# A change to a kernel

A Trainium2 kernel in raw Bass. Each change is traced through the code before it is run; then its result is given, and at the end why.

## The inputs

From the reference program:

~~~python
kernel_name = 'mk_vit_tower_d1_tok_img256_r4_bb9d0c'
~~~

The reference program's inputs, by name, type and shape:

~~~text
x: float32 [32, 64, 75, 3]
L0_tok_A: float32 [75, 75]
L0_tok_W0: float32 [3, 128]
L0_tok_b0: float32 [128]
L0_tok_g0: float32 [128]
L0_tok_be0: float32 [128]
L0_tok_m0: float32 [128]
L0_tok_v0: float32 [128]
L0_tok_W1: float32 [128, 128]
L0_tok_b1: float32 [128]
L0_tok_g1: float32 [128]
L0_tok_be1: float32 [128]
L0_tok_m1: float32 [128]
L0_tok_v1: float32 [128]
L0_tok_W2: float32 [128, 64]
L0_tok_b2: float32 [64]
L0_tok_g2: float32 [64]
L0_tok_be2: float32 [64]
L0_tok_m2: float32 [64]
L0_tok_v2: float32 [64]
L0_attn_ln1_w: float32 [64]
L0_attn_ln1_b: float32 [64]
L0_attn_in_proj_w: float32 [128, 64]
L0_attn_conv_w: float32 [64, 1, 3]
L0_attn_conv_b: float32 [64]
L0_attn_ssm_B: float32 [64, 8]
L0_attn_ssm_C: float32 [64, 8]
L0_attn_ssm_D: float32 [64]
L0_attn_out_proj_w: float32 [64, 64]
L0_attn_ln2_w: float32 [64]
L0_attn_ln2_b: float32 [64]
L0_attn_fc1_w: float32 [256, 64]
L0_attn_fc1_b: float32 [256]
L0_attn_fc2_w: float32 [64, 256]
L0_attn_fc2_b: float32 [64]
L0_ffn_ln1_w: float32 [64]
L0_ffn_ln2_w: float32 [64]
L0_ffn_wq: float32 [64, 64]
L0_ffn_wk: float32 [32, 64]
L0_ffn_wv: float32 [32, 64]
L0_ffn_wo: float32 [64, 64]
L0_ffn_router_w: float32 [8, 64]
L0_ffn_w1: float32 [8, 170, 64]
L0_ffn_w2: float32 [8, 64, 170]
L0_ffn_w3: float32 [8, 170, 64]
~~~

## The kernel

This version passes the check below. Parts that the changes do not touch are left out, as marked.

~~~python
from contextlib import ExitStack
import numpy as np
import concourse.bass as bass
from concourse import mybir
F32 = mybir.dt.float32
F32R = mybir.dt.float32r
BF16 = mybir.dt.bfloat16
ALU = mybir.AluOpType
ACT = mybir.ActivationFunctionType
AX = mybir.AxisListType
P = 128
SEQS, T, V, CIN, C1, C = 32, 64, 75, 3, 128, 64
FRAMES = SEQS * T
TILES = FRAMES // P
# ... lines 15 to 27 left out
PRODUCTS = [(0, 0), (0, 1), (0, 2), (1, 0), (1, 1), (2, 0)]
XR = len(PRODUCTS) * CIN + 3
LOADS = 16 * 3
TWO_ONES = float(np.array([0x3F803F80], np.uint32).view(np.float32)[0])
FFB = 4
NH, HD, NKV, NE = 4, 16, 2, 8
HID = int(8 / 3 * C)
NHID = NE * HID
NHB = -(-NHID // P)
MASKED = -1e30
GT = 4
# ... lines 39 to 45 stand in the diff
PIECES = 4
PARTS = 3
CHUNKS = TILES // CHUNK
MOE_BLOCKS = CHUNKS * NHB
LAG = 4
UPS = 4
LANES = 2
def tiles_of(g):
    return slice(g * GT, (g + 1) * GT)
def lane_tiles(g):
    return slice(g % LANES * GT, (g % LANES + 1) * GT)
def steps_for(g):
    return -(-(g + 1) * GT * P // SF)
FIRST_GROUP = dict(
    last_layer=6, h_tokens=9, rsqrt_0=9, h_residual=10, x_rsqrt_0=10, normalise_0=11, x_norm_0=11, turn_0=12,
    scale_0=13, mixer_in=13, copy_xc=14, silu_z=14, convolve=14, silu_xc=15, skip=15, turn_xc=16, copy_tok=17,
    running_sums=17, gate_y=18, mixer_out=19, add_mixer=20, square_1=21, rsqrt_1=21, add_x=22, normalise_1=23,
    turn_1=24, scale_1=25, fc1_a=25, gelu_a=26, fc1_b=27, gelu_b=28, fc2=29, add_mlp=30, square_2=31,
    rsqrt_2=31, x_rsqrt_2=32, normalise_2=33, x_norm_2=33, turn_2=34, scale_2=35, qk_0=35, rotate_0=36, qk_1=37,
    rotate_1=38, fold=39, keys_a=40, keys_b=40, make_values=41, copy_values=42, scores_0=42, mask_0=43,
    scores_1=44, shift_0=44, mask_1=45, exp_0=45, probs_0=46, shift_1=46, copy_p0=47, exp_1=47, probs_1=48,
    copy_p1=49, values=50, divide=51, turn_y=52, copy_y=53, project=53, add_attention=54, rsqrt_3=54,
    residual=55, scale_twice=57, turn_tokens=58, tokens_high=59, tokens_low=59, router=60, logits=61,
    router_exp=62, first=61, second=63, gates=65)
# ... lines 70 to 83 stand in the diff
    running_sums=99, gate_y=100, mixer_out=101, add_mixer=102, square_1=103, rsqrt_1=103, add_x=104,
    normalise_1=105, turn_1=106, scale_1=107, fc1_a=107, gelu_a=108, fc1_b=109, gelu_b=110, fc2=111,
    add_mlp=113, square_2=114, rsqrt_2=114, x_rsqrt_2=115, normalise_2=116, x_norm_2=116, turn_2=117,
    scale_2=118, qk_0=118, rotate_0=119, qk_1=120, rotate_1=121, fold=122, keys_a=123, keys_b=123,
    make_values=124, copy_values=125, scores_0=125, mask_0=126, scores_1=127, shift_0=127, mask_1=128,
    exp_0=128, probs_0=129, shift_1=129, copy_p0=130, exp_1=130)
THIRD_TAIL = dict(
    probs_1=0, copy_p1=1, values=2, divide=2, turn_y=4, copy_y=4, project=6, add_attention=7, rsqrt_3=7, residual=9,
    scale_twice=12, turn_tokens=14, tokens_high=14, tokens_low=15, router=17, logits=17, first=24, second=28,
    router_exp=45, gates=48)
LAST = dict(
    last_layer=1, h_tokens=1, rsqrt_0=1, h_residual=2, x_rsqrt_0=2, normalise_0=4, x_norm_0=4, turn_0=6, scale_0=6,
    mixer_in=7, copy_xc=7, convolve=7, silu_z=8, silu_xc=9, skip=9, turn_xc=10, copy_tok=10, running_sums=11, gate_y=11,
    mixer_out=13, add_mixer=13, square_1=13, rsqrt_1=13, add_x=14, normalise_1=17, turn_1=19, scale_1=19, fc1_a=20,
    fc1_b=21, gelu_a=21, gelu_b=21, fc2=25, add_mlp=24, square_2=24, rsqrt_2=24, x_rsqrt_2=25, normalise_2=28,
    x_norm_2=28, turn_2=31, scale_2=31, qk_0=32, qk_1=32, rotate_0=32, rotate_1=33, fold=35, keys_a=35, keys_b=35,
    make_values=36, copy_values=36, scores_0=38, scores_1=39, mask_0=39, mask_1=40, shift_0=41, shift_1=42, exp_0=45,
    exp_1=45, probs_0=48, probs_1=48, copy_p0=48, copy_p1=48, values=50, divide=50, turn_y=52, copy_y=52, project=53,
    add_attention=53, rsqrt_3=53, residual=54, scale_twice=56, turn_tokens=58, tokens_high=58, tokens_low=59,
    router=61, logits=61, first=67, router_exp=67, second=69, gates=71)
WRITES_BANK = ("last_layer", "turn_0", "mixer_in", "turn_xc", "running_sums", "mixer_out", "turn_1", "fc1_a", "fc1_b",
               "fc2", "turn_2", "qk_0", "qk_1", "fold", "make_values", "scores_0", "scores_1", "probs_0", "probs_1",
               "values", "turn_y", "project", "turn_tokens", "router")
# ... lines 107 to 109 left out
def last_write(g, s):
    before = [name for name in WRITES_BANK if WHEN[g][name] <= s]
    return before[-1] if before else None
# ... lines 113 to 117 left out
    return LAG + 2 if k % NHB == 0 else LAG
def tile_bank(n):
    return 4 + n % 2
def offsets(parts):
    at, out = 0, {}
    for name, n in parts:
        out[name] = (at, n)
        at += n
    return out, at
GCN_PARTS = [("at", V), ("w0", C1), ("w0_less", C1), ("w0_more", C1), ("bn0", 2 * C1), ("part", 2),
# ... lines 128 to 134 stand in the diff
              ("head", NH), ("expert", TILES * NE)]
MOE_PARTS = [("w1", NHID), ("w3", NHID), ("w2", NHB * 2 * C)]
def block_of_hidden(b):
    first, last = b * P, min((b + 1) * P, NHID) - 1
    return last - first + 1, first // HID, last // HID - first // HID + 1
GCN_AT, GCN_N = offsets(GCN_PARTS)
TAIL_AT, TAIL_N = offsets(TAIL_PARTS)
MOE_AT, MOE_N = offsets(MOE_PARTS)
def program(nc, x, gcn, tail, moe, out):
    ctx = ExitStack()
    with ctx:
        def sb(name, shape, dt=F32):
            return ctx.enter_context(nc.sbuf_tensor(name, shape, dt))
        def sem(name):
            return ctx.enter_context(nc.semaphore(name))
# ... lines 150 to 152 left out
        def g(name, rows=P):
            at, n = GCN_AT[name]
            return gcn_sb[0:rows, at:at + n]
        def w(name, r0=0, r1=P):
            at, n = TAIL_AT[name]
            return tail_sb[r0:r1, at:at + n]
        def m(name, rows=P):
            at, n = MOE_AT[name]
            return moe_sb[0:rows, at:at + n]
# ... lines 162 to 166 left out
        buf_ch = sb("buf_ch", [P, LANES, 2 * GP * 2 * NH * T])
        buf_ff = sb("buf_ff", [P, LANES, FFB, GC])
# ... lines 169 to 177 left out
        at = 2 * BLOCKS * C1
# ... lines 179 to 207 left out
        n_ch = sb("n_ch", [P, LANES, GC])
        xc_pad = sb("xc_pad", [P, LANES, 2 * GT, T + 2])
# ... lines 210 to 212 left out
        xc_ch, cv_ch, cw_ch, z_ch = (buf_ch[:, :, n * GC:(n + 1) * GC] for n in range(4))
# ... lines 214 to 216 left out
        vb = sb("vb", [P, LANES, GP * 2 * 2 * NKV * 2 * VW])
        n_twice = sb("n_twice", [P, LANES, GT, 2, C])
        f_r = sb("f_r", [P, TILES * P], F32R)
        n_s = LANES * 2 * GP * NH * T
        sm = moe_sb[:, 0:n_s].rearrange("p (l a n) -> p l a n", l=LANES, a=2)
        n_l = LANES * GT * NE
        lg, ep, oh1, oh2, tmp8 = (moe_sb[:, n_s + n * n_l:n_s + (n + 1) * n_l]
                                  .rearrange("p (j e) -> p j e", e=NE) for n in range(5))
        at = n_s + 5 * n_l
        gate = moe_sb[:, at:at + TILES * NE].rearrange("p (j e) -> p j e", e=NE)
        assert at + TILES * NE <= MOE_AT["w2"][0]
# ... lines 228 to 238 left out
        eo = buf_1[:, 0:CHUNK * NE * C].rearrange("p (t n) -> p t n", t=CHUNK)
        act_h = buf_1[:, CHUNK * NE * C:CHUNK * NE * C + UPS * CT].rearrange("p (b n) -> p b n", b=UPS)
        ps = ctx.enter_context(nc.psum_tensor("ps", [P, 8, 512], F32))
# ... lines 242 to 245 left out
        ones_ready, rows_stored = sem("ones_ready"), sem("rows_stored")
        pad_rows, idle_ready = sem("pad_rows"), sem("idle_ready")
        at_loaded, first_stored, w0_moved = sem("at_loaded"), sem("first_stored"), sem("w0_moved")
# ... lines 249 to 298 left out
        block = ctx.enter_context(nc.Block())
        def load_rows(engine, part, half):
            n, row = 3 - part, (0, 3, 5)[part] * CIN
            engine.dma_start(gxr[row:row + n * CIN, half, :],
                             gx_rows[part:part + 1, :, half * GF // 2:(half + 1) * GF // 2, :]
                             .rearrange("p c f v -> p c (f v)").to_broadcast([n, CIN, GF // 2 * V])
                             ).then_inc(rows_loaded[half], 16)
        @block.sync
        def _(sp):
            first, rest = GCN_AT[FIRST][0], GCN_AT[REST_FROM][0]
            sp.dma_start(gcn_sb[0:V, 0:first], gcn[0:V, 0:first]).then_inc(at_loaded, 16)
            sp.dma_start(gcn_sb[0:XR, first:rest], gcn[0:XR, first:rest]).then_inc(gcn_loaded, 16)
            sp.dma_start(gcn_sb[:, rest:], gcn[:, rest:]).then_inc(gcn_rest_loaded, 16)
            for j in range(GTILES):
# ... lines 313 to 319 left out
                else:
                    for half, stored_half in enumerate((first_stored, rows_stored)):
                        frames = slice(half * GF // 2, (half + 1) * GF // 2)
                        sp.dma_start(gx_rows[:, :, frames, :].rearrange("p c f v -> f (p c) v"),
                                     gx_parts[frames].rearrange("f p c v -> f (p c) v")).then_inc(stored_half, 16)
                    sp.wait_ge(ones_ready, 1)
# ... lines 326 to 330 left out
                for half in range(2):
                    if (2 * j + half) * STEPS // 2 >= NSTEP:
                        continue
                    if j == 0:
                        sp.wait_ge((first_stored, rows_stored)[half], 16)
                    if j:
                        sp.wait_ge(h1_summed, 2 * (STEPS * (j - 1) + STEPS // 2 * (half + 1)))
                    for part in range(3):
                        if (j, half, part) == (0, 0, 1):
                            continue
                        load_rows(sp, part, half)
# ... lines 342 to 344 left out
            for c in range(CHUNKS - 1):
                tiles = slice(CHUNK * c, CHUNK * (c + 1))
# ... lines 347 to 353 left out
        @block.tensor
        def _(pe):
# ... lines 356 to 360 left out
                    mm = pe.matmul(gx_ps[:, c * V:(c + 1) * V], x_tile[:, c * GF:(c + 1) * GF], g("at", V),
                                   start=True, stop=True)
# ... lines 363 to 384 left out
            def layer1(par):
                for v in range(2):
                    cols = slice(v * HALF, (v + 1) * HALF)
# ... lines 388 to 391 left out
            def keep_running(n):
                for _ in range(n):
                    pe.matmul(ps[:, 6, 0:C1], idle[:], idle[:], start=True, stop=True)
            pe.wait_ge(idle_ready, 1)
            keep_running(WARM[0])
            pe.wait_ge(at_loaded, 16)
            gx_sums(0)
            keep_running(WARM[1])
            pe.wait_ge(gcn_rest_loaded, 16)
            pe.matmul(ps[:, 0, 0:V], g("mean_v", V), g("a", V), start=True, stop=True).then_inc(mean_summed, 1)
            pe.wait_ge(w0_ready, 1)
            pe.wait_ge(first_stored, 16)
            keep_running(WARM[2])
# ... lines 405 to 410 stand in the diff
            layer0(1)
            pe.wait_ge(w1g_low, 1)
            def tile(i, steps):
                at = i * STEPS
                for s in range(steps or STEPS):
                    if not steps or s + 2 < steps:
                        if (s + 2) % (STEPS // 2) == 0:
                            j, half = divmod((s + 2) // (STEPS // 2), 2)
                            pe.wait_ge(rows_loaded[half], LOADS * (i + j + 1))
                        layer0(s + 2, at + s + 2)
                    if not steps or s + 1 < steps:
                        if steps and s + 2 == steps:
                            for half in range(2):
                                pe.wait_ge(h1_ready[half], at + s + 2)
                        mix((s + 1) % 2, 2 * (at + s))
                    else:
                        pe.wait_ge(wl_ready, 2 * PIECES)
                        for k in range(UPS // 2):
                            up(k)
                        pe.wait_ge(g_ready, 2 * (at + s + 1))
# ... lines 431 to 438 stand in the diff
                            pieces(grp, s)
            def turn_pairs(src, g, done):
                for p in range(GP):
                    j = g * GT + 2 * p
                    mm = pe.transpose(ps[:, bank_of(g), p * P:(p + 1) * P], src[:, j:j + 2, :], ident)
                mm.then_inc(done, 1)
            def last_layer(g):
                pe.wait_ge(h2w_free, 2 + steps_for(g))
                if g == 0:
                    pe.wait_ge(tail_loaded, 16)
# ... lines 449 to 459 left out
            def mixer_in(g):
                pe.wait_ge(norm_ch[g % LANES], 3 * (g // LANES) + 1)
                for n, name in enumerate(("bd_xc", "bd_z")):
                    mm = pe.matmul(ps[:, bank_of(g), n * GC:(n + 1) * GC], w(name), n_ch[:, g % LANES, :],
# ... lines 464 to 470 left out
            def running_sums(g):
# ... lines 472 to 476 left out
            def mixer_out(g):
# ... lines 478 to 482 left out
            def fc1(g, pair):
# ... lines 484 to 489 left out
                bank = (bank_of(g), other_bank(g))[pair]
                for n in range(2):
                    fb = 2 * pair + n
                    mm = pe.matmul(ps[:, bank, n * GC:(n + 1) * GC], w("bd_fc1")[:, fb * P:(fb + 1) * P],
                                   n_ch[:, g % LANES, :], start=True, stop=True)
                mm.then_inc(fc1_summed[g % LANES], 1)
            def fc2(g):
                pe.wait_ge(gelu_ready[g % LANES], FFB * (g // LANES + 1))
                for p in range(GP):
                    for fb in range(FFB):
                        mm = pe.matmul(ps[:, bank_of(g), p * P:(p + 1) * P], ff[:, g % LANES, fb, p * P:(p + 1) * P],
                                       w("bd_fc2")[:, fb * P:(fb + 1) * P],
                                       start=(fb == 0), stop=(fb == FFB - 1))
                mm.then_inc(fc2_summed[g % LANES], 1)
            def queries_keys(g, par):
                if par == 0:
                    pe.wait_ge(norm_ch[g % LANES], 3 * (g // LANES) + 3)
# ... lines 507 to 516 stand in the diff
                for par in range(2):
                    mm = pe.matmul(ps[:, bank_of(g), par * GC:(par + 1) * GC], w("fold"), qk[:, g % LANES, par, 1, :],
                                   start=True, stop=True)
                mm.then_inc(kf_summed[g % LANES], 1)
            def make_values(g):
                if other_bank(g) == bank_of(g):
                    pe.wait_ge(kb_ready[g % LANES], 2 * (g // LANES + 1))
                else:
                    pe.wait_ge(qk_ready[g % LANES], 2 * (g // LANES + 1))
                for p in range(GP):
                    for q in range(2):
                        at = p * P + q * T
                        for a in range(2):
                            mm = pe.matmul(ps[a * T:(a + 1) * T, other_bank(g), (2 * p + q) * C:(2 * p + q + 1) * C],
                                           n_ch[:, g % LANES, at:at + T], w("wv"), start=True, stop=True)
                mm.then_inc(v_summed[g % LANES], 1)
            def scores(g, par):
                bank = (bank_of(g), other_bank(g))[par]
# ... lines 535 to 542 left out
                for k in range(GP):
                    for q in range(2):
                        at = k * P + q * T
                        mm = pe.matmul(ps[q * T:(q + 1) * T, bank, k * NH * T:(k + 1) * NH * T],
                                       qk[:, g % LANES, par, 0, at:at + T],
# ... lines 548 to 550 left out
            def turn_probs(g, par):
                pe.wait_ge(exp_ready[g % LANES], 2 * (g // LANES) + par + 1)
                bank = (bank_of(g), other_bank(g))[par]
# ... lines 554 to 557 left out
                for b in range(GP * NKV):
                    mm = pe.transpose(ps[:, bank, b * P:(b + 1) * P], sm[:, g % LANES, par, b * P:(b + 1) * P], ident)
                mm.then_inc(pt_turned[g % LANES], 1)
            def values(g):
                pe.wait_ge(pt_ready[g % LANES], 2 * (g // LANES) + 2)
                for k in range(GP):
                    for par in range(2):
                        for q in range(2):
                            for kv in range(NKV):
                                at = (((k * 2 + q) * 2 + par) * NKV + kv) * 2 * VW
                                o = ((k * 2 + par) * NKV + kv) * 2 * VW
                                b = k * NKV + kv
                                mm = pe.matmul(ps[q * T:(q + 1) * T, bank_of(g), o:o + 2 * VW],
                                               sm[:, g % LANES, par, b * P + q * T:b * P + (q + 1) * T],
# ... lines 572 to 576 left out
            def project_y(g):
                pe.wait_ge(y_ch[g % LANES], g // LANES + 1)
                for p in range(GP):
                    mm = pe.matmul(ps[:, bank_of(g), p * P:(p + 1) * P], n_ch[:, g % LANES, p * P:(p + 1) * P], w("bd_wo"),
# ... lines 581 to 588 left out
            def router(g):
                pe.wait_ge(f_ready[g % LANES], g // LANES + 1)
                for k in range(GT):
                    j = g * GT + k
                    mm = pe.matmul(ps[:, bank_of(g), k * NE:(k + 1) * NE], f_r[:, j * P:(j + 1) * P].bitcast(F32),
                                   w("router"), start=True, stop=True)
                mm.then_inc(lg_summed[g % LANES], 1)
            def bank_read(g, name):
                k, n = g // LANES, g % LANES
                if name == "last_layer":
                    pe.wait_ge(h_read[n], k + 1)
                if name in ("turn_0", "turn_1", "turn_2"):
                    pe.wait_ge(norm_ch[n], 3 * k + ("turn_0", "turn_1", "turn_2").index(name) + 1)
                if name == "mixer_in":
                    pe.wait_ge(z_silu[n], k + 1)
                if name == "turn_xc":
                    pe.wait_ge(xc_tok_ready[n], k + 1)
                if name == "running_sums":
                    pe.wait_ge(yz_ready[n], k + 1)
                if name == "mixer_out":
                    pe.wait_ge(squared[n], 4 * k + 2)
                if name == "fc1_a":
                    pe.wait_ge(gelu_ready[n], FFB * k + 2)
                if name == "fc1_b":
                    pe.wait_ge(gelu_ready[n], FFB * k + 4)
                if name == "fc2":
                    pe.wait_ge(h_new_ready[n], k + 1)
                if name in ("qk_0", "qk_1"):
                    pe.wait_ge(qk_ready[n], 2 * k + ("qk_0", "qk_1").index(name) + 1)
                if name == "fold":
                    pe.wait_ge(kb_ready[n], 2 * k + 2)
                if name == "make_values":
                    pe.wait_ge(v_ready[n], 2 * k + 2)
                if name in ("scores_0", "scores_1"):
                    pe.wait_ge(s_masked[n], 2 * k + ("scores_0", "scores_1").index(name) + 1)
                if name in ("probs_0", "probs_1"):
                    pe.wait_ge(pt_ready[n], 2 * k + ("probs_0", "probs_1").index(name) + 1)
                if name == "values":
                    pe.wait_ge(y_ready[n], k + 1)
                if name == "turn_y":
                    pe.wait_ge(y_ch[n], k + 1)
                if name == "project":
                    pe.wait_ge(x4_ready[n], k + 1)
                if name == "turn_tokens":
                    pe.wait_ge(f_ready[n], k + 1)
                if name == "router":
                    pe.wait_ge(lg_ready[n], k + 1)
            def pieces(g, s):
# ... lines 637 to 647 left out
                if at["running_sums"] == s:
                    running_sums(g)
                if at["mixer_out"] == s:
                    mixer_out(g)
                if at["turn_1"] == s:
                    turn_norm(1, g)
                if at["fc1_a"] == s:
                    fc1(g, 0)
                if at["fc1_b"] == s:
                    fc1(g, 1)
                if at["fc2"] == s:
                    fc2(g)
# ... lines 660 to 665 left out
                if at["fold"] == s:
                    fold_keys(g)
                if at["make_values"] == s:
                    make_values(g)
                if at["scores_0"] == s:
# ... lines 671 to 685 left out
                if at["router"] == s:
                    router(g)
            def up(k):
                c, b = divmod(k, NHB)
                rows = block_of_hidden(b)[0]
# ... lines 691 to 693 left out
                if k >= UPS:
                    pe.wait_ge(hh_ready, k - UPS + 1)
                part = slice(b * P, b * P + rows)
                tokens = f_r[:, c * CT:(c + 1) * CT]
                for n, (hi, lo) in enumerate(((w1_h, w1_l), (w3_h, w3_l))):
                    o = ps[0:rows, k % UPS, n * CT:(n + 1) * CT]
# ... lines 700 to 702 left out
            def down(k):
                c, b = divmod(k, NHB)
                rows, e, ne = block_of_hidden(b)
# ... lines 706 to 708 left out
                for t in range(CHUNK):
# ... lines 710 to 712 left out
                    mm = pe.matmul(ps[:, tile_bank(n), e * C:(e + ne) * C], hh[0:rows, b, t * P:(t + 1) * P],
                                   m("w2", rows)[:, b * 2 * C:(b * 2 + ne) * C], start=(b == 0),
# ... lines 715 to 721 left out
            for j in range(MOE_BLOCKS + LAG):
                if UPS // 2 <= j < MOE_BLOCKS:
                    up(j)
                while done < MOE_BLOCKS and done + down_lag(done) <= j:
# ... lines 726 to 729 left out
        @block.scalar
        def _(act):
# ... lines 732 to 748 left out
                act.activation(split(h2[:, par, :], 2), h2_ps, ACT.Relu, bias=c1[:, 0:1],
                               scale=bn_t[:, 1, C1:C1 + 1]).then_inc(h2_ready, 1)
            guesses = [0]
            def rsqrt_guess(t):
                guesses[0] += 1
                act.wait_ge(inverse_ready, guesses[0])
                act.activation(t, t, ACT.Sqrt).then_inc(guess_ready, 1)
            act.dma_start(x_tile[:], x[0:V, :]).then_inc(x_loaded, 16)
            act.wait_ge(idle_ready, 1)
            act.activation(idle_root[:], idle[:, 0:1], ACT.Sqrt)
# ... lines 759 to 770 stand in the diff
            act.wait_ge(bn1_ready, 1)
            def tile(i, steps):
                at = i * STEPS
                for s in range(steps or STEPS):
                    if not steps or s + 2 < steps:
                        h1_relu(at + s + 2, s % 2)
                    if not steps or s + 1 < steps:
                        g_copy(at + s + 1, (s + 1) % 2)
# ... lines 779 to 785 stand in the diff
                        act.wait_ge(rows_stored, 16 * (i + s // STEPS + 1))
                        gx_copy(i + s // STEPS + 1)
            def silu(k):
                rows = block_of_hidden(k % NHB)[0]
                act.wait_ge(e_summed, k + 1)
                act.activation(act_h[0:rows, k % UPS, :], ps[0:rows, k % UPS, 0:CT], ACT.Silu).then_inc(silu_ready, 1)
            def norm_scale(n, g, scale, bias=None):
                act.wait_ge(norm_turned[g % LANES], 3 * (g // LANES) + n + 1)
                if bias is None:
                    act.activation(n_ch[:, g % LANES, :], ps[:, bank_of(g), 0:GC], ACT.Copy,
                                   scale=scale).then_inc(norm_ch[g % LANES], 1)
                else:
                    act.activation(n_ch[:, g % LANES, :], ps[:, bank_of(g), 0:GC], ACT.Identity, bias=bias,
                                   scale=scale).then_inc(norm_ch[g % LANES], 1)
            def copy_xc(g):
                act.wait_ge(xz_summed[g % LANES], g // LANES + 1)
                act.activation(xc_pad[:, g % LANES, 0:GT, 2:T + 2],
                               ps[:, bank_of(g), 0:GC].rearrange("p (q t) -> p q t", t=T),
                               ACT.Copy).then_inc(xc_copied[g % LANES], 1)
            def silu_z(g):
                act.wait_ge(xz_summed[g % LANES], g // LANES + 1)
                act.activation(z_ch[:, g % LANES, :], ps[:, bank_of(g), GC:2 * GC],
# ... lines 808 to 815 left out
            def copy_xc_tok(g):
                act.wait_ge(xc_turned[g % LANES], g // LANES + 1)
                act.activation(xc_tok[:, g % LANES, :, :].rearrange("p a b -> p (a b)"), ps[:, bank_of(g), 0:GC],
                               ACT.Copy).then_inc(xc_tok_ready[g % LANES], 1)
            def gelu(g, pair):
                act.wait_ge(fc1_summed[g % LANES], 2 * (g // LANES) + pair + 1)
                bank = (bank_of(g), other_bank(g))[pair]
                for n in range(2):
                    fb = 2 * pair + n
                    act.activation(ff[:, g % LANES, fb, :], ps[:, bank, n * GC:(n + 1) * GC], ACT.Gelu,
                                   bias=w("fc1_b")[:, fb:fb + 1]).then_inc(gelu_ready[g % LANES], 1)
# ... lines 827 to 832 left out
            def copy_values(g):
                act.wait_ge(v_summed[g % LANES], g // LANES + 1)
                spread = vb[:, g % LANES, :].rearrange("p (n e v) -> p n e v", e=2, v=VW)
                for a in range(2):
                    rows = slice(a * T, (a + 1) * T)
                    act.activation(spread[rows, :, a, 0:HD],
                                   ps[rows, other_bank(g), 0:GP * 2 * C].rearrange("p (n v) -> p n v", v=HD),
                                   ACT.Copy).then_inc(v_ready[g % LANES], 1)
            def exponents(g, par):
                act.wait_ge(s_shifted[g % LANES], 2 * (g // LANES) + par + 1)
                s = sm[:, g % LANES, par, :]
                act.activation(s, s, ACT.Exp, scale=HD ** -0.5).then_inc(exp_ready[g % LANES], 1)
# ... lines 845 to 848 left out
            def y_copy(g):
                act.wait_ge(y_turned[g % LANES], g // LANES + 1)
                act.activation(n_ch[:, g % LANES, :], ps[:, bank_of(g), 0:GC], ACT.Copy).then_inc(y_ch[g % LANES], 1)
# ... lines 852 to 855 left out
            def router_exp(g):
                act.wait_ge(lg_ready[g % LANES], g // LANES + 1)
                act.activation(ep[:, lane_tiles(g), :], lg[:, lane_tiles(g), :], ACT.Exp).then_inc(lexp_ready[g % LANES], 1)
            def pieces(g, s):
# ... lines 860 to 876 left out
                if at["scale_1"] == s:
                    norm_scale(1, g, w("ln2_w"), w("ln2_b"))
                if at["gelu_a"] == s:
                    gelu(g, 0)
                if at["gelu_b"] == s:
                    gelu(g, 1)
                if at["scale_2"] == s:
                    norm_scale(2, g, w("rms1_w"))
                if at["keys_a"] == s:
                    key_blocks(g, 0)
                if at["keys_b"] == s:
                    key_blocks(g, 1)
                if at["copy_values"] == s:
# ... lines 890 to 899 stand in the diff
                    y_copy(g)
                if at["tokens_high"] == s:
                    tokens_high(g)
                if at["router_exp"] == s:
                    router_exp(g)
            def beside(s):
                if s < PIECES:
                    if s == 0:
                        act.wait_ge(moe_loaded, 16)
                    hi, name = ((w1_h, "w1"), (w3_h, "w3"))[s // 2]
                    half = slice(s % 2 * NHID // 2, (s % 2 + 1) * NHID // 2)
                    act.activation(hi[:, half], m(name)[:, half], ACT.Copy).then_inc(wh_ready, 1)
                for grp in range(NG):
                    pieces(grp, s)
            with act.Fori(0, LOOP) as i:
# ... lines 915 to 921 stand in the diff
        @block.gpsimd
        def _(pool):
            pool.memset(idle[:], 0.0).then_inc(idle_ready, 1)
            pool.memset(w0_b[:], 0.0).then_inc(pad_rows, 1)
            pool.memset(buf_g[:], TWO_ONES).then_inc(ones_ready, 1)
            pool.wait_ge(gcn_loaded, 16)
            pool.tensor_tensor(w0s[:], g("w0", XR), g("w0_less", XR), ALU.subtract).then_inc(w0_moved, 1)
            def weigh(par):
                for n in range(PARTS):
                    cols = slice(n * SF // PARTS, (n + 1) * SF // PARTS)
# ... lines 932 to 935 left out
            def tile(i, steps, rest):
                for s in range(steps):
# ... lines 938 to 948 left out
            def weights_low(n):
                hi, lo, name = ((w1_h, w1_l, "w1"), (w3_h, w3_l, "w3"))[n // PIECES]
                piece = slice(n % PIECES * NHID // PIECES, (n % PIECES + 1) * NHID // PIECES)
# ... lines 952 to 954 left out
            def inverse_root(g, norm, scale, eps):
                rows = tiles_of(g)
                e, y, t = row_v[:, norm, rows], row_t[:, 0, norm, rows], row_t[:, 1, norm, rows]
                link(pool.tensor_scalar(e, row_s[:, rows], scale, eps, ALU.mult, ALU.add))
                link(pool.tensor_tensor(y, e, exponent[:, norm, rows], ALU.pow))
# ... lines 960 to 970 left out
            def x_norm(g):
                rows = tiles_of(g)
                pool.tensor_tensor(x_tok[:, rows, :], d_tok[:, rows, :],
                                   row_t[:, 1, 0, rows].rearrange("p (a o) -> p a o", o=1).to_broadcast([P, GT, C]),
                                   ALU.mult).then_inc(x_ready[g % LANES], 1)
            def add_x(g):
# ... lines 977 to 983 left out
            def pieces(g, s):
# ... lines 985 to 991 left out
                if at["rsqrt_1"] == s:
                    rsqrt(g, 1, 1e-5)
                if at["add_x"] == s:
                    add_x(g)
# ... lines 996 to 1017 left out
            for a in range(2):
                pool.memset(spread[a * T:(a + 1) * T, :, a, HD:VW], 1.0).then_inc(vb_ones, 1)
# ... lines 1020 to 1025 left out
            def expert_sum(c):
                two = slice(CHUNK * c, CHUNK * (c + 1))
                pool.wait_ge(eo_gated, CHUNK * (c + 1))
                pool.wait_ge(resid_ready, c * CHUNK // GT + 1)
                n = NE * C // 2
# ... lines 1031 to 1035 left out
            for k in range(MOE_BLOCKS + 1):
                for grp in range(NG):
                    pieces(grp, REST + k)
                if k and k % NHB == 0 and k < MOE_BLOCKS:
                    expert_sum(k // NHB - 1)
            pool.wait_ge(eo_gated, TILES - 1)
            half = NE * C // 2
# ... lines 1043 to 1046 left out
        @block.vector
        def _(dve):
# ... lines 1049 to 1117 left out
            def g_low_part(k, par):
                for v in range(2):
                    cols = slice(v * HALF, (v + 1) * HALF)
# ... lines 1121 to 1133 left out
            def hidden(k):
                b = k % NHB
                rows = block_of_hidden(b)[0]
                dve.wait_ge(silu_ready, k + 1)
                dve.tensor_tensor(hh[0:rows, b, :], act_h[0:rows, k % UPS, :], ps[0:rows, k % UPS, CT:2 * CT],
                                  ALU.mult).then_inc(hh_ready, 1)
            def vertex_sum(k, par, col):
                dve.wait_ge(h2_free, k + 3)
                dve.tensor_reduce(sums[:, col], split(h2w[:, par, :], SF), AX.X, ALU.add).then_inc(h2w_free, 1)
            for k in range(4):
                h1_relu(k, k % 2)
                if k:
                    g_low_part(k - 1, (k - 1) % 2)
                else:
                    last_layer_weights()
            def tile(i, steps):
                at = i * STEPS
                for s in range(steps or STEPS):
# ... lines 1152 to 1160 stand in the diff
                        g_low_part(at + s + 3, (s + 3) % 2)
                    if s % STEPS == 0 and not (steps and s + STEPS > steps):
                        gx_left_parts(i + s // STEPS + 1)
                    if steps:
                        beside(s)
            def tiles(t, g):
                return t[:, tiles_of(g), :]
            def tile_cols(t, g):
                return tiles(t, g).rearrange("p j c -> p (j c)")
            def row(ap):
# ... lines 1171 to 1193 left out
            def convolve(g):
                pad = xc_pad[:, g % LANES, 0:GT, :]
                cv, c2nd = (t[:, g % LANES, :].rearrange("p (q t) -> p q t", t=T) for t in (cv_ch, cw_ch))
                dve.wait_ge(xc_copied[g % LANES], g // LANES + 1)
                link(dve.tensor_scalar(cv, pad[:, :, 2:T + 2], cw[:, 2:3], w("conv_b"), ALU.mult, ALU.add))
                link(dve.scalar_tensor_tensor(out=c2nd, in0=pad[:, :, 1:T + 1], scalar=cw[:, 1:2], in1=cv,
                                              op0=ALU.mult, op1=ALU.add))
                dve.scalar_tensor_tensor(out=cv, in0=pad[:, :, 0:T], scalar=cw[:, 0:1], in1=c2nd,
                                         op0=ALU.mult, op1=ALU.add).then_inc(conv_ready[g % LANES], 1)
            def gate_y(g):
# ... lines 1204 to 1206 left out
                link(dve.scalar_tensor_tensor(out=cv, in0=ps[:, bank_of(g), 0:GC], scalar=bcs[:, 0:1],
# ... lines 1208 to 1211 left out
            def add_mixer(g):
                dve.wait_ge(x_ready[g % LANES], 2 * (g // LANES) + 1)
                dve.wait_ge(mix_summed[g % LANES], g // LANES + 1)
                link(dve.tensor_tensor(tile_cols(x_new, g), tile_cols(x_tok, g), ps[:, bank_of(g), 0:GC], ALU.add))
                centre(tiles(x_new, g), g)
            def add_mlp(g):
                dve.wait_ge(x_added[g % LANES], g // LANES + 1)
                dve.wait_ge(fc2_summed[g % LANES], g // LANES + 1)
                dve.tensor_tensor(tile_cols(h_new, g), tile_cols(h_tok, g), ps[:, bank_of(g), 0:GC],
# ... lines 1221 to 1229 left out
            causal = w("causal").rearrange("p (a s) -> p a s", a=1).to_broadcast([P, GP * NH, T])
# ... lines 1231 to 1239 left out
            def shift(g, par):
                s = split(sm[:, g % LANES, par, :], GP * NH)
                dve.tensor_tensor(s, s, bcast(mx[:, g % LANES, par, :], T),
                                  ALU.subtract).then_inc(s_shifted[g % LANES], 1)
            def divide(g):
# ... lines 1245 to 1247 left out
                link(dve.reciprocal(r, o[:, :, HD:VW]))
                dve.tensor_tensor(tiles(y_tok, g).rearrange("p j (h v) -> p (j h) v", h=NH),
                                  o[:, :, 0:HD], r.to_broadcast([P, GT * NH, HD]), ALU.mult).then_inc(y_ready[g % LANES], 1)
            def add_attention(g):
                dve.wait_ge(x_ready[g % LANES], 2 * (g // LANES) + 2)
                dve.wait_ge(wo_summed[g % LANES], g // LANES + 1)
                dve.tensor_tensor(tile_cols(x_new, g), tile_cols(x_tok, g), ps[:, bank_of(g), 0:GC],
# ... lines 1255 to 1263 left out
            def tokens_low(g):
                cols = slice(g * GT * P, (g + 1) * GT * P)
# ... lines 1266 to 1271 left out
            all_expert = w("expert").rearrange("p (j e) -> p j e", e=NE)
            def router_logits(g):
                l, largest = own(lg, g), r_a[:, tiles_of(g)]
                logits = ps[:, bank_of(g), 0:GT * NE].rearrange("p (j e) -> p j e", e=NE)
                dve.wait_ge(lg_summed[g % LANES], g // LANES + 1)
                link(dve.tensor_reduce(largest, logits, AX.X, ALU.max))
                dve.tensor_tensor(l, logits, bcast(largest, NE), ALU.subtract).then_inc(lg_ready[g % LANES], 1)
            def router_first(g):
# ... lines 1280 to 1283 left out
                link(dve.tensor_tensor(own(oh1, g), x, bcast(index, NE), ALU.is_equal))
            def router_second(g):
# ... lines 1286 to 1289 left out
                link(dve.tensor_tensor(t, o2, bcast(largest, NE), ALU.is_equal))
                link(dve.tensor_tensor(t, t, x, ALU.mult))
                link(dve.tensor_reduce(index, t, AX.X, ALU.min))
                link(dve.tensor_tensor(o2, x, bcast(index, NE), ALU.is_equal))
                link(dve.tensor_tensor(o1, o1, o2, ALU.add))
            def router_gates(g):
# ... lines 1296 to 1303 left out
                link(dve.tensor_tensor(tiles(gate, g), o, bcast(inverse, NE), ALU.mult))
            def pieces(g, s):
# ... lines 1306 to 1315 left out
                if at["gate_y"] == s:
                    gate_y(g)
                if at["add_mixer"] == s:
                    add_mixer(g)
                if at["square_1"] == s:
                    mean_square(tiles(d_tok, g), g)
                if at["normalise_1"] == s:
                    normalise(g, 1)
                if at["add_mlp"] == s:
                    add_mlp(g)
                if at["square_2"] == s:
# ... lines 1327 to 1331 left out
                if at["rotate_1"] == s:
                    rotate(g, 1)
                if at["mask_0"] == s:
# ... lines 1335 to 1351 left out
                if at["first"] == s:
                    router_first(g)
                if at["second"] == s:
                    router_second(g)
                if at["gates"] == s:
# ... lines 1357 to 1367 left out
            with dve.Fori(0, LOOP) as i:
                tile(i, 0)
            tile(LOOP, REST)
            def weigh(c, t):
                j = c * CHUNK + t
                if t == 0:
                    dve.wait_ge(eo_summed, c + 1)
                    if c:
                        dve.wait_ge(out_ready, c)
                dve.tensor_tensor(eo[:, t, :].rearrange("p (e c) -> p e c", e=NE),
                                  ps[:, tile_bank(j), :].rearrange("p (e c) -> p e c", e=NE),
# ... lines 1379 to 1385 stand in the diff
                    weigh(c, 0)
                    weigh(c, 1)
                for k in range(NG if j >= LAG else 0):
                    pieces(k, REST + j - LAG)
            half = NE * C // 2
            while half >= C:
                dve.wait_ge(eo_gated, TILES)
                link(dve.tensor_tensor(eo[:, 1, 0:half], eo[:, 1, 0:half], eo[:, 1, half:2 * half], ALU.add))
                half //= 2
            dve.wait_ge(resid_ready, NG)
            dve.tensor_tensor(y_tok[:, TILES - 1, :], eo[:, 1, 0:C], h_tok[:, TILES - 1, :], ALU.add).then_inc(last_ready, 1)
def layout(inputs):
    f = {k: np.asarray(v) for k, v in inputs.items()}
    tok = lambda n: f["L0_tok_" + n]
    at = lambda n: f["L0_attn_" + n]
    fn = lambda n: f["L0_ffn_" + n]
    bn = lambda i, rows: np.concatenate([np.broadcast_to(tok(f"{n}{i}"), (rows, tok(f"{n}{i}").shape[0]))
                                         for n in ("g", "v", "b", "m", "be")], axis=1)
    def pack(parts, where, width):
        out = np.zeros((P, width), np.float32)
# ... lines 1406 to 1409 left out
    w0, w0_less, w0_more = np.zeros((3, XR, C1), np.float32)
    w0[:XR - 3] = np.tile(tok("W0"), (len(PRODUCTS), 1))
    w0[XR - 3:], w0_less[XR - 3:], w0_more[XR - 3:] = tok("b0"), tok("m0"), tok("be0")
    takes = np.concatenate([np.repeat([part for _, part in PRODUCTS], CIN), np.arange(3)])
    mix = np.zeros((BR, 2, 2 * V), np.float32)
# ... lines 1415 to 1418 left out
    gcn = pack({
        "at": tok("A").T, "a": tok("A"), "w1": tok("W1"), "w2": tok("W2"), "w0": w0,
        "bn0": bn(0, XR)[:, 0:2 * C1], "bn2": bn(2, P), "w0_less": w0_less, "w0_more": w0_more,
        "bn1": np.stack([tok(f"{n}1") for n in ("g", "v", "b", "m", "be")], axis=1),
        "part": -(takes[:, None] > np.arange(2)[None, :]).astype(np.float32),
        "mix": mix, "ident": np.eye(P, dtype=np.float32), "mean_v": np.full((V, P), 1.0 / V, np.float32),
    }, GCN_AT, GCN_N)
    x = np.zeros((GTILES * GF, V, CIN), np.float32)
    x[:FRAMES] = f["x"].reshape(FRAMES, V, CIN)
    x = x.reshape(GTILES, GF, V, CIN).transpose(0, 2, 3, 1).reshape(GTILES * V, CIN * GF)
    def diag2(a):
        out = np.zeros((2 * a.shape[0], 2 * a.shape[1]), np.float32)
        out[:a.shape[0], :a.shape[1]] = a
        out[a.shape[0]:, a.shape[1]:] = a
        return out
# ... lines 1434 to 1439 stand in the diff
    turned = lambda a: np.concatenate([a.reshape(NH * HD, C), a[:, swap].reshape(NH * HD, C)]).T
    inv_freq = 1.0 / 10000.0 ** (np.arange(0, HD, 2, dtype=np.float32) / HD)
    freqs = np.outer(np.arange(T, dtype=np.float32), inv_freq)
    emb = np.concatenate([freqs, freqs], axis=-1)
    sign = np.where(np.arange(HD) < HD // 2, -1.0, 1.0).astype(np.float32)
    cos, sin = np.cos(emb).T, np.sin(emb).T * sign[:, None]
    rope = np.concatenate([np.tile(cos, (NH, 2)), np.tile(sin, (NH, 2))]).astype(np.float32)
    s, t = np.arange(P)[:, None], np.arange(P)[None, :]
    same = s // T == t // T
    eye = np.eye(C, dtype=np.float32)
    tail = pack({
        "bd_xc": diag2(at("in_proj_w")[:C].T), "bd_z": diag2(at("in_proj_w")[C:].T),
        "bd_out": diag2(at("out_proj_w").T),
# ... lines 1453 to 1459 stand in the diff
        "conv_b": twice(at("conv_b")), "ssm_b": twice(at("ssm_B")), "ssm_c": twice(at("ssm_C")),
        "ssm_d": twice(at("ssm_D")), "ln2_w": twice(at("ln2_w")), "ln2_b": twice(at("ln2_b")),
        "fc1_b": np.concatenate([at("fc1_b").reshape(FFB, C).T] * 2),
        "rms1_w": twice(fn("ln1_w")), "rms2_w": twice(fn("ln2_w")),
        "tri": (same & (s <= t)).astype(np.float32),
        "causal": np.where(np.arange(T)[None, :] <= s % T, 0.0, MASKED).astype(np.float32),
        "rope": rope, "fold": np.block([[eye, eye], [eye, eye]]).astype(np.float32),
        "head": (np.arange(P)[:, None] % (NH * HD) // HD == np.arange(NH)[None, :]).astype(np.float32),
        "expert": np.broadcast_to(np.tile(np.arange(NE) - NE, TILES), (P, TILES * NE)).astype(np.float32),
    }, TAIL_AT, TAIL_N)
    up = lambda a: twice(a.reshape(NHID, C).T)
    w2 = np.zeros((P, NHB, 2, C), np.float32)
    for b in range(NHB):
        rows, e, _ = block_of_hidden(b)
        for r in range(rows):
            expert, k = divmod(b * P + r, HID)
            w2[r, b, expert - e] = fn("w2")[expert, :, k]
    moe = pack({
        "w1": up(fn("w1")), "w3": up(fn("w3")),
# ... lines 1479 to 1481 left out
def kernel(**inputs):
# ... lines 1483 to 1490 left out
    return r.results[0]["out"].reshape(SEQS, T, C)
~~~

## The check

Each version is built for the chip and then run in the instruction-level simulator with its race detector on. The run must end, and the outputs must be finite and agree with the reference within bounds. A version can fail by a data race, a semaphore race, a deadlock, NaN or inf, wrong values, a read of memory that it has not written, or a refusal by the build. The simulator fills memory that was never written with NaN and refuses most reads of bytes that still belong to an earlier tile.

## Change 1, to the kernel above

~~~diff
--- before.py
+++ after.py
@@ -39,7 +39,7 @@
 VW = HD + 1
 CHUNK = 2
 CT = CHUNK * P
-WARM = (22, 50, 36)
+WARM = (22, 50, 64, 12)
 NG = TILES // GT
 GP = GT // 2
 GC = GP * P
@@ -70,14 +70,14 @@
 SECOND_GROUP = dict(
     last_layer=49, h_tokens=50, rsqrt_0=50, h_residual=51, x_rsqrt_0=51, normalise_0=52, x_norm_0=52, turn_0=53,
     scale_0=54, mixer_in=57, copy_xc=58, silu_z=58, convolve=58, silu_xc=59, skip=59, turn_xc=60, copy_tok=61,
-    running_sums=61, gate_y=62, mixer_out=65, add_mixer=66, square_1=67, rsqrt_1=67, add_x=68, normalise_1=69,
-    turn_1=70, scale_1=71, fc1_a=73, gelu_a=74, fc1_b=75, gelu_b=76, fc2=77, add_mlp=78, square_2=79,
+    running_sums=61, gate_y=62, mixer_out=66, add_mixer=67, square_1=68, rsqrt_1=68, add_x=69, normalise_1=70,
+    turn_1=71, scale_1=72, fc1_a=73, gelu_a=74, fc1_b=75, gelu_b=76, fc2=77, add_mlp=78, square_2=79,
     rsqrt_2=79, x_rsqrt_2=80, normalise_2=81, x_norm_2=81, turn_2=82, scale_2=83, qk_0=83, rotate_0=84, qk_1=85,
-    rotate_1=86, fold=87, keys_a=88, keys_b=88, make_values=89, copy_values=90, scores_0=90, mask_0=94,
+    rotate_1=86, fold=88, keys_a=89, keys_b=89, make_values=90, copy_values=91, scores_0=91, mask_0=94,
     scores_1=97, shift_0=95, mask_1=98, exp_0=98, probs_0=99, shift_1=99, copy_p0=100, exp_1=100, probs_1=101,
     copy_p1=102, values=105, divide=106, turn_y=107, copy_y=109, project=109, add_attention=110, rsqrt_3=110,
     residual=111, scale_twice=115, turn_tokens=116, tokens_high=117, tokens_low=117, router=118, logits=119,
-    router_exp=120, first=120, second=122, gates=123)
+    router_exp=120, first=120, second=124, gates=125)
 THIRD_GROUP = dict(
     last_layer=90, h_tokens=91, rsqrt_0=91, h_residual=92, x_rsqrt_0=92, normalise_0=93, x_norm_0=93, turn_0=94,
     scale_0=95, mixer_in=95, copy_xc=96, silu_z=96, convolve=96, silu_xc=97, skip=97, turn_xc=98, copy_tok=99,
@@ -128,7 +128,7 @@
              ("bn1", 5), ("bn2", 5 * C), ("a", V), ("mean_v", P), ("mix", 2 * 2 * V), ("w1", C1), ("w2", C), ("ident", P)]
 FIRST, REST_FROM = "w0", "bn1"
 TAIL_PARTS = [("bd_xc", P), ("bd_z", P), ("bd_out", P), ("bd_fc1", FFB * P), ("bd_fc2", FFB * P),
-              ("bd_wo", P), ("wq", P), ("wk", P), ("wv", 2 * NKV * HD), ("router", NE),
+              ("bd_wo", P), ("wq", 2 * P), ("wk", 2 * P), ("wv", 2 * NKV * HD), ("router", NE),
               ("fc2_b", C), ("ln1_w", 1), ("ln1_b", 1), ("conv_w", 3), ("conv_b", 1), ("ssm_b", 8),
               ("ssm_c", 8), ("ssm_d", 1), ("ln2_w", 1), ("ln2_b", 1), ("fc1_b", FFB), ("rms1_w", 1),
               ("rms2_w", 1), ("tri", P), ("causal", T), ("rope", P), ("fold", P),
@@ -405,6 +405,7 @@
             pe.wait_ge(mean_ready, 1)
             pe.wait_ge(rows_loaded[0], LOADS)
             layer0(0)
+            keep_running(WARM[3])
             pe.wait_ge(h1_ready[0], 1)
             pe.wait_ge(h1_ready[1], 1)
             mix(0)
@@ -431,8 +432,8 @@
                     pe.wait_ge(h2_ready, at + s + 1)
                     layer1(s % 2)
                     if s % STEPS == 0 and not (steps and s + STEPS > steps):
-                        if steps and last_write(1, s):
-                            bank_read(1, last_write(1, s))
+                        if steps and last_write(1, s - 1):
+                            bank_read(1, last_write(1, s - 1))
                         gx_sums(i + s // STEPS + 1)
                     if steps:
                         for grp in range(NG):
@@ -507,10 +508,9 @@
                 elif other_bank(g) == bank_of(g):
                     pe.wait_ge(qk_ready[g % LANES], 2 * (g // LANES) + 1)
                 bank = (bank_of(g), other_bank(g))[par]
-                rows = slice(par * C, (par + 1) * C)
                 for n, name in enumerate(("wq", "wk")):
-                    mm = pe.matmul(ps[:, bank, n * GC:(n + 1) * GC], w(name, par * C, par * C + C),
-                                   n_ch[rows, g % LANES, :], start=True, stop=True)
+                    mm = pe.matmul(ps[:, bank, n * GC:(n + 1) * GC], w(name)[:, par * P:(par + 1) * P],
+                                   n_ch[:, g % LANES, :], start=True, stop=True)
                 mm.then_inc(qk_summed[g % LANES], 1)
             def fold_keys(g):
                 pe.wait_ge(qk_ready[g % LANES], 2 * (g // LANES) + 2)
@@ -759,12 +759,12 @@
             act.wait_ge(gx_summed, 1)
             act.activation(gx_parts[:, 0, :, :].rearrange("f c v -> f (c v)"), gx_ps, ACT.Copy).then_inc(gx_part0, 1)
             rsqrt_guess(bn_t[0:XR, 0, 0:C1])
+            act.wait_ge(first_stored, 16)
+            act.wait_ge(ones_ready, 1)
+            load_rows(act, 1, 0)
             rsqrt_guess(bn_t[:, 0, C1:])
             act.wait_ge(gcn_rest_loaded, 16)
             act.activation(w1g_h[:], g("w1"), ACT.Copy).then_inc(w1g_high, 1)
-            act.wait_ge(first_stored, 16)
-            act.wait_ge(ones_ready, 1)
-            load_rows(act, 1, 0)
             h1_relu(0, 0)
             g_copy(0, 0)
             h1_relu(1, 1)
@@ -779,7 +779,7 @@
                     if steps:
                         beside(s)
                     if s + 1 == steps:
-                        for k in range(UPS // 2):
+                        for k in range(UPS):
                             silu(k)
                     h2_relu(at + s, s % 2)
                     if s % STEPS == 0 and not (steps and s + STEPS > steps):
@@ -890,10 +890,10 @@
                     copy_values(g)
                 if at["exp_0"] == s:
                     exponents(g, 0)
+                if at["exp_1"] == s:
+                    exponents(g, 1)
                 if at["copy_p0"] == s:
                     probs_copy(g, 0)
-                if at["exp_1"] == s:
-                    exponents(g, 1)
                 if at["copy_p1"] == s:
                     probs_copy(g, 1)
                 if at["copy_y"] == s:
@@ -915,7 +915,7 @@
                 tile(i, 0)
             tile(LOOP, REST)
             for j in range(MOE_BLOCKS):
-                if j >= UPS // 2:
+                if j >= UPS:
                     silu(j)
                 for grp in range(NG if j >= LAG else 0):
                     pieces(grp, REST + j - LAG)
@@ -1152,9 +1152,10 @@
                     if not steps or s + 4 < steps:
                         h1_relu(at + s + 4, s % 2)
                     col = bass.ds(i * GF + s * SF, SF) if not steps else slice(i * GF + s * SF, i * GF + (s + 1) * SF)
+                    if steps and s + 2 >= steps:
+                        for k in range(UPS // 2):
+                            hidden(k + UPS // 2 * (s + 2 - steps))
                     if s + 1 == steps:
-                        for k in range(UPS // 2):
-                            hidden(k)
                         weigh_last(at + s, s % 2)
                     vertex_sum(at + s, s % 2, col)
                     if not steps or s + 3 < steps:
@@ -1379,7 +1380,7 @@
                                   gate[:, j, :].rearrange("p (e c) -> p e c", c=1).to_broadcast([P, NE, C]),
                                   ALU.mult).then_inc(eo_gated, 1)
             for j in range(MOE_BLOCKS + LAG):
-                if UPS // 2 <= j < MOE_BLOCKS:
+                if UPS <= j < MOE_BLOCKS:
                     hidden(j)
                 c, left = divmod(j - LAG, NHB)
                 if left == NHB - 1 and c >= 0:
@@ -1434,6 +1435,9 @@
     def twice(a):
         a = a.reshape(C, -1)
         return np.concatenate([a, a])
+    def apart(a):
+        none = np.zeros_like(a)
+        return np.block([[a, none], [none, a]])
     swap = np.concatenate([np.arange(HD // 2, HD), np.arange(HD // 2)])
     wq = fn("wq").reshape(NH, HD, C)
     wk = np.repeat(fn("wk").reshape(NKV, HD, C), NH // NKV, axis=0)
@@ -1453,7 +1457,7 @@
         "bd_fc1": np.concatenate([diag2(at("fc1_w")[b * C:(b + 1) * C].T) for b in range(FFB)], axis=1),
         "bd_fc2": np.concatenate([diag2(at("fc2_w")[:, b * C:(b + 1) * C].T) for b in range(FFB)], axis=1),
         "bd_wo": diag2(fn("wo").T),
-        "wq": twice(turned(wq)), "wk": twice(turned(wk)), "wv": diag2(fn("wv").T),
+        "wq": apart(turned(wq)), "wk": apart(turned(wk)), "wv": diag2(fn("wv").T),
         "router": twice(fn("router_w").T),
         "fc2_b": np.broadcast_to(at("fc2_b"), (P, C)),
         "ln1_w": twice(at("ln1_w")), "ln1_b": twice(at("ln1_b")), "conv_w": twice(at("conv_w")),
~~~

### Trace

1. Hunks in order.
- `WARM` gains a fourth entry.
- `SECOND_GROUP` moves `mixer_out` to `scale_1`, `fold` (87→88) to `scores_0`, and `second`/`gates`.
- `TAIL_PARTS` doubles the columns of `wq` and `wk`.
- PE: `keep_running(WARM[3])` goes between `layer0(0)` and `mix(0)`, writing bank 6.
- PE: `bank_read` before `gx_sums` uses `last_write(1, s - 1)`.
- PE: `queries_keys` contracts over 128 rows with new weight slices.
- ACT: `load_rows(act, 1, 0)` is issued earlier.
- ACT: the last tower step runs `silu` for `range(UPS)` instead of `range(UPS // 2)`.
- ACT: `exp_1` is tested before `copy_p0`.
- ACT: the later loop calls `silu(j)` only from `j >= UPS`.
- DVE: the last two tower steps each run two `hidden`; the later loop starts at `UPS`.
- Host: `apart` builds block-diagonal `wq`, `wk`.

2. `keep_running` writes `ps[:, 6, 0:C1]`. Could that destroy what `layer0(0)` has just written? The banks of `layer0` and `mix` are in left-out lines. PE `up` uses banks 0 to 3 and `tile_bank` 4 and 5, but neither fixes the tower's banks. The earlier calls show only that `idle` is legal and ready through `idle_ready`. Nothing printed shows a clash; this stays unproven.

3. `queries_keys`: `w(name)[:, par * P:(par + 1) * P]` is [128, 128], and `n_ch[:, g % LANES, :]` is [128, 256]. The output is 256 fp32 columns in one bank, twice, for 512 in all. `turned(wq)` is [64, 128], so `apart` gives [128, 256], matching `2 * P`. For `par` 0, rows 64 to 127 of the weights are zero, so only rows 0 to 63 contribute, as before; for `par` 1 it is the reverse. The zeros multiply `n_ch` rows that norm_scale wrote over all partitions, so they are finite. Values agree. Growth is 256 columns of fp32, 1 KiB per partition for the tail; the total cannot be formed.

4. ACT's early load waits `first_stored` for 16. The store is SP's DMA, which follows `gx_part0` (incremented just before) and the left parts on DVE. Could DVE need the second `rsqrt_guess`, now behind this wait, before it makes the left parts? The DVE order is in lines 1049 to 1117, left out. `ones_ready` comes from Pool's third memset, which has no printed wait before it. The second guess needs `inverse_ready` 2, and `w1g_high` now comes later. Nothing printed closes a cycle.

5. `last_write(1, s - 1)`: is the named bank read already possible? `gx_sums` runs before `pieces(grp, s)`, so a write placed at `s` has not been issued. The old table has a group-1 write at 60 (`turn_xc`), so a `STEPS` of 10 would have stalled there; 8 fits all of the old table. With 8, at s = 88 the new `fold` is at 88, and `last_write(1, 87)` is `qk_1`, waiting `qk_ready[1] >= 2`. That is right for the write-after-read before `gx_sums`.

6. The other direction: at s = 88, `gx_sums` is followed at once by `fold_keys(1)`, whose only printed wait is `qk_ready` for 2, already met. ACT's `gx_copy` comes after `h2_relu(at + 88)`. For a write one step later, PE's `pe.wait_ge(h2_ready, at + s + 1)` puts ACT past the copy; a write in the same step has no such cover. If gx shares group 1's bank, as `bank_read(1, ...)` suggests, fold's 512 columns may race the copy. `gx_ps`, `bank_of`, `STEPS` and the head of PE `pieces` are left out, so this is possible and not proven.

7. ACT's `exp_1` before `copy_p0`: group 1 has `copy_p0=100, exp_1=100`. `exponents(1, 1)` waits `s_shifted` 2, from `shift_1=99`, which does not wait for the copy of probs 0. In LAST, `exp_1=45` and `copy_p0=48`, so the swap is idle. `probs_copy` then follows unchanged. Closed.

8. The last tower step. With `steps` = REST, take s = REST - 1. ACT, in order:
- `if s + 1 == steps: for k in range(UPS): silu(k)`, k = 0, 1, 2, 3;
- then `h2_relu(at + s, s % 2)`, which carries `.then_inc(h2_ready, 1)`.
`silu(k)` begins `act.wait_ge(e_summed, k + 1)`, so `silu(2)` needs 3 and `silu(3)` needs 4.

9. Who brings `e_summed` to 3? PE at the same s takes the `else` branch: `for k in range(UPS // 2): up(k)`, so `up(0)` and `up(1)` only. With one completed `up` per count (the increment is left out, but `silu(k)` pairs with `up(k)` by `k + 1`), `e_summed` is 2. PE next runs `pe.wait_ge(g_ready, 2 * (at + s + 1))`, then `pe.wait_ge(h2_ready, at + s + 1)`. `up(2)` stands only in the later loop, `if UPS // 2 <= j < MOE_BLOCKS: up(j)`, after the tile has ended.

10. Can `h2_ready` reach `at + s + 1` another way? `h2_relu` is called once per step, and calls 0 to at + s - 1 give at + s. The last increment comes from the call behind `silu(3)`. The Trainium skill's PSUM page says that the ScalarE queue is strict FIFO and that an engine-attached update fires on completion, so `h2_relu` cannot pass a waiting `silu(2)`. ACT waits for `up(2)`; PE, before `up(2)`, waits for that `h2_relu`. The cycle is closed. In the earlier code `silu(0)` and `silu(1)` needed 1 and 2, both available, so the cycle is new.

11. DVE: at s = REST - 2 it runs `hidden(0)` and `hidden(1)`, and at REST - 1 `hidden(2)` and `hidden(3)`. The first pair needs `silu_ready` 1 and 2, which ACT can give once `up(0)` and `up(1)` run. `hidden(2)` needs `silu(2)` and joins the stall. In the later loops the index sets from `UPS` on match for both engines, so no block is done twice.

12. Ranking: the ACT/PE cycle at the last tower step rests on printed lines and holds on every schedule. The possible gx bank race at s = 88 would come earlier, but depends on unseen bank assignments and possible unseen waits. The forecast is a hang, with ACT in `silu(2)` and PE at the last `h2_ready` wait.

Verdict before the run: it deadlocks (chance of passing: 4 in 100).

### Result

The version passed the check.

## Why change 1 passed

A near version deadlocked:

~~~text
DeadlockException: Deadlock detected!
simulate(): machine quiescent with 26 timeline(s) still parked — deadlock:
  core 0 I-312: parked on SemWait { wait: SyncWait { sync_type: semaphore, id: 110, ant_name: Some("gx_part2"), wait_mode: sem_ge_imm, wait_value: Some(18), wait_reg: None }, receive_overhead_ns: 0 }
  core 0 I-3558: parked on SemWait { wait: SyncWait { sync_type: semaphore, id: 187, ant_name: Some("kb_ready_1"), wait_mode: sem_ge_imm, wait_value: Some(2), wait_reg: None }, receive_overhead_ns: 12 }
[cut]
~~~

From that version to this one:

~~~diff
--- before.py
+++ after.py
@@ -433,6 +433,6 @@
                     layer1(s % 2)
                     if s % STEPS == 0 and not (steps and s + STEPS > steps):
-                        if steps and last_write(1, s):
-                            bank_read(1, last_write(1, s))
+                        if steps and last_write(1, s - 1):
+                            bank_read(1, last_write(1, s - 1))
                         gx_sums(i + s // STEPS + 1)
                     if steps:
~~~

The place most easily broken is the group 1 bank check before `gx_sums`. The change moves `fold` from 87 to 88. PE runs that check before `pieces(grp, s)`, so a write scheduled at `s` has not been issued yet.

With `last_write(1, s)` at s = 88 the name is "fold", and `bank_read` waits `pe.wait_ge(kb_ready[n], 2 * k + 2)`, which is 2 for g = 1. The key blocks that raise it need `fold_keys(1)`, which stands behind that wait on the same queue. The message shows `kb_ready_1` parked at 2. The park on `gx_part2` at 18 is likely a consumer of the `gx_sums` held back; the cut message does not name the pair.

`last_write(1, s - 1)` picks `qk_1` (85), already issued, and waits `qk_ready[1]` for 2. The old line stood in the passing kernel, protected by `fold=87`. The deciding rule comes from the code: a queue must not wait on work it issues later.

The last step is also safe. `layer1` feeds `h2_relu`, so PE's wait for `at + s + 1` ahead of `layer1` must include one increment beyond the relus. PE can therefore issue the last `layer1`, leave the tile and reach `up(2)` and `up(3)`, which free `silu(2)` and `silu(3)`.

On a chip. No chip run of this version is shown, and a pass in the simulator leaves that open.

The trace in hindsight. Step 10 is wrong. It says "calls 0 to at + s - 1 give at + s" and treats `h2_ready` as starting from zero, so that PE needs the very relu behind `silu(3)`. That start was never checked. The printed `pe.wait_ge(h2_ready, at + s + 1)` stands before `layer1(s % 2)`, whose result that relu reads. Under step 10's count even the first tower step would hang in the passing kernel. `2 + steps_for(g)` on `h2w_free` shows the same style of offset.

Step 11's "joins the stall" and step 12's ranking fall with it. Step 6 is off by one as well: the wait one step later covers `h2_relu` of step s, not the `gx_copy` after it. Its possible bank race was not reported in the passing run; the line that orders it is not printed. Step 7 omits that `FIRST_GROUP` (47) and the third group (130) also share the slot. Step 5 was right and names the wait that saved the version.

To carry over. When pieces move in a step table, check that no wait taken before the pieces of step `s` needs a piece that the same queue issues at `s` or later. Before calling a cycle on a counter, test its assumed starting value against a step of the passing kernel.
